# First-choice FFN stage: expert weights and biases loaded during the bidirectional stage, row loads paced by finished results

A Trainium2 kernel in raw Bass, reviewed for correctness before it was run.

## The reference

~~~python
import numpy as np
import jax
import jax.numpy as jnp
def _softmax(x, axis=-1):
    return jax.nn.softmax(x, axis=axis)
def _gelu(x):
    return jax.nn.gelu(x, approximate=True)
def _silu(x):
    return jax.nn.silu(x)
def _sigmoid(x):
    return jax.nn.sigmoid(x)
def _layernorm(x, axis=-1, eps=1e-05):
    m = jnp.mean(x, axis=axis, keepdims=True)
    v = jnp.var(x, axis=axis, keepdims=True)
    return (x - m) / jnp.sqrt(v + eps)
def _scatter_add(tgt, idx, src, axis=0):
    return tgt.at[idx].add(src)
def _segment_sum(src, seg, n):
    return jax.ops.segment_sum(src, seg, n)
kernel_name = 'mk_flamingo_gated_d2_seqx_r4_fdd3f1'
def setup_inputs(seed: int=0):
    np.random.seed(seed)
    _w = jnp.asarray
    def _rec_inputs():
        import jax
        import jax.numpy as jnp
        _rk = jax.random.key(seed)
        x = 7.22e-05 + 1 * jax.random.normal(jax.random.fold_in(_rk, 1), (32, 128, 256), jnp.float32)
        _lenS = 128 - jax.random.randint(jax.random.fold_in(_rk, 7), (32,), 0, max(1, 128 // 4) + 1, jnp.int32)
        _lenS2 = 128 - jax.random.randint(jax.random.fold_in(_rk, 8), (32,), 0, max(1, 128 // 4) + 1, jnp.int32)
        _ctx_1024P = jax.random.normal(jax.random.fold_in(_rk, 11), (32, 16, 256), jnp.float32)
        _ctx_1024c = jax.random.dirichlet(jax.random.fold_in(_rk, 511), 0.3 * jnp.ones((16,), jnp.float32), (32, 128))
        _ctx_1024t = jnp.einsum('bsk,bkd->bsd', _ctx_1024c, _ctx_1024P)
        _ctx_1024t = _ctx_1024t * jax.lax.rsqrt(jnp.mean(jnp.square(_ctx_1024t)) + 1e-12) * 0.953939
        ctx_1024 = 4.13588e-05 + 0.999923 * (_ctx_1024t + 0.3 * jax.random.normal(jax.random.fold_in(_rk, 611), (32, 128, 256), jnp.float32))
        _validS = jnp.arange(128)[None, :] < _lenS[:, None]
        _validS2 = jnp.arange(128)[None, :] < _lenS2[:, None]
        _causal = jnp.tril(jnp.ones((128, 128), dtype=bool))
        mask_BxS2_ik0 = jnp.where(jnp.broadcast_to(_validS2[:, :], (32, 128)), 0, 1).astype(jnp.int32)
        _g = jax.random.normal(jax.random.fold_in(_rk, 9001), (2, 2), jnp.float32)
        _g = jnp.sign(_g) * jnp.maximum(jnp.abs(_g), 1.0) + (_g == 0) * 1.0
        g_xattn = _g[0]
        g_ffn = _g[1]
        return (x, ctx_1024, mask_BxS2_ik0, g_xattn, g_ffn)
    x, ctx_1024, mask_BxS2_ik0, g_xattn, g_ffn = _rec_inputs()
    def _L0_xattn_setup():
        import jax, jax.numpy as jnp
        import numpy as np
        import math
        N_HEADS = 16
        HDIM = 256
        NEG_INF = -1e+20
        key = jax.random.key(seed)
        ks = jax.random.split(key, 12)
        B, Q, K, D = (4, 512, 512, 256)
        xavier = lambda k, shape: jax.random.normal(k, shape, jnp.float32) * math.sqrt(2.0 / (shape[0] + shape[1]))
        return {'query': jax.random.normal(ks[0], (B, Q, D), jnp.float32), 'key': jax.random.normal(ks[1], (B, K, D), jnp.float32), 'value': jax.random.normal(ks[2], (B, K, D), jnp.float32), 'mask': jax.random.randint(ks[3], (B, K), 0, 2, jnp.int32), 'Wq': xavier(ks[4], (D, HDIM)), 'bq': jnp.zeros((HDIM,), jnp.float32), 'Wk': xavier(ks[5], (D, HDIM)), 'bk': jnp.zeros((HDIM,), jnp.float32), 'Wv': xavier(ks[6], (D, HDIM)), 'bv': jnp.zeros((HDIM,), jnp.float32), 'Wo': xavier(ks[7], (HDIM, HDIM)), 'bo': jnp.zeros((HDIM,), jnp.float32)}
    _L0_xattn_all = _L0_xattn_setup()
    _L0_xattn_in = {k: v for k, v in _L0_xattn_all.items() if k in ('Wq', 'bq', 'Wk', 'bk', 'Wv', 'bv', 'Wo', 'bo')}
    del _L0_xattn_all
    def _L0_ffn_setup():
        import jax, jax.numpy as jnp
        import numpy as np
        B, S, H = (4, 512, 256)
        E = 8
        GS = 2
        NG = E // GS
        F = int(H * 4 * (2.0 / 3.0))
        key = jax.random.key(seed)
        ks = jax.random.split(key, 7)
        sc_h = 1.0 / np.sqrt(H)
        sc_f = 1.0 / np.sqrt(F)
        return {'x': jax.random.normal(ks[0], (B, S, H), dtype=jnp.float32), 'Wr': jax.random.normal(ks[1], (H, E), dtype=jnp.float32) * sc_h, 'br': jnp.zeros((E,), dtype=jnp.float32), 'W_up': jax.random.normal(ks[2], (NG, H, F), dtype=jnp.float32) * sc_h, 'b_up': jax.random.normal(ks[3], (NG, F), dtype=jnp.float32) * 0.01, 'W_down': jax.random.normal(ks[4], (E, F, H), dtype=jnp.float32) * sc_f, 'b_down': jax.random.normal(ks[5], (E, H), dtype=jnp.float32) * 0.01}
    _L0_ffn_all = _L0_ffn_setup()
    _L0_ffn_in = {k: v for k, v in _L0_ffn_all.items() if k in ('Wr', 'br', 'W_up', 'b_up', 'W_down', 'b_down')}
    del _L0_ffn_all
    def _L1_xattn_setup():
        import jax, jax.numpy as jnp
        import numpy as np
        B, L_ENC, L_DEC, D = (16, 128, 128, 256)
        key = jax.random.key(seed)
        k1, k2, k3, k4, k5, k6 = jax.random.split(key, 6)
        encoder_hc = jax.random.normal(k1, (B, L_ENC, D), dtype=jnp.float32)
        decoder_hq = jax.random.normal(k2, (B, L_DEC, D), dtype=jnp.float32)
        w_sim = jax.random.normal(k3, (3 * D,), dtype=jnp.float32) * 0.02
        b_sim = jax.random.normal(k4, (1,), dtype=jnp.float32) * 0.02
        W_qv = jax.random.normal(k5, (4 * D, D), dtype=jnp.float32) * 0.02
        b_qv = jax.random.normal(k6, (D,), dtype=jnp.float32) * 0.02
        return {'encoder_hc': encoder_hc, 'decoder_hq': decoder_hq, 'w_sim': w_sim, 'b_sim': b_sim, 'W_qv': W_qv, 'b_qv': b_qv}
    _L1_xattn_all = _L1_xattn_setup()
    _L1_xattn_in = {k: v for k, v in _L1_xattn_all.items() if k in ('w_sim', 'b_sim', 'W_qv', 'b_qv')}
    del _L1_xattn_all
    def _L1_ffn_setup():
        import jax, jax.numpy as jnp
        import numpy as np
        H = 256
        E = 8
        B, S = (4, 512)
        key = jax.random.key(seed)
        k1, k2, k3, k4 = jax.random.split(key, 4)
        x = jax.random.normal(k1, (B, S, H), dtype=jnp.float32)
        wg = jax.random.normal(k2, (H, E), dtype=jnp.float32) * 0.02
        W = jax.random.normal(k3, (E, H, H), dtype=jnp.float32) * 0.02
        b = jax.random.normal(k4, (E, H), dtype=jnp.float32) * 0.02
        return {'x': x, 'wg': wg, 'W': W, 'b': b}
    _L1_ffn_all = _L1_ffn_setup()
    _L1_ffn_in = {k: v for k, v in _L1_ffn_all.items() if k in ('wg', 'W', 'b')}
    del _L1_ffn_all
    return {'x': x, 'ctx_1024': ctx_1024, 'mask_BxS2_ik0': mask_BxS2_ik0, 'g_xattn': g_xattn, 'g_ffn': g_ffn, 'L0_xattn_Wq': _L0_xattn_in['Wq'], 'L0_xattn_bq': _L0_xattn_in['bq'], 'L0_xattn_Wk': _L0_xattn_in['Wk'], 'L0_xattn_bk': _L0_xattn_in['bk'], 'L0_xattn_Wv': _L0_xattn_in['Wv'], 'L0_xattn_bv': _L0_xattn_in['bv'], 'L0_xattn_Wo': _L0_xattn_in['Wo'], 'L0_xattn_bo': _L0_xattn_in['bo'], 'L0_ffn_Wr': _L0_ffn_in['Wr'], 'L0_ffn_br': _L0_ffn_in['br'], 'L0_ffn_W_up': _L0_ffn_in['W_up'], 'L0_ffn_b_up': _L0_ffn_in['b_up'], 'L0_ffn_W_down': _L0_ffn_in['W_down'], 'L0_ffn_b_down': _L0_ffn_in['b_down'], 'L1_xattn_w_sim': _L1_xattn_in['w_sim'], 'L1_xattn_b_sim': _L1_xattn_in['b_sim'], 'L1_xattn_W_qv': _L1_xattn_in['W_qv'], 'L1_xattn_b_qv': _L1_xattn_in['b_qv'], 'L1_ffn_wg': _L1_ffn_in['wg'], 'L1_ffn_W': _L1_ffn_in['W'], 'L1_ffn_b': _L1_ffn_in['b']}
def reference(x, ctx_1024, mask_BxS2_ik0, g_xattn, g_ffn, L0_xattn_Wq, L0_xattn_bq, L0_xattn_Wk, L0_xattn_bk, L0_xattn_Wv, L0_xattn_bv, L0_xattn_Wo, L0_xattn_bo, L0_ffn_Wr, L0_ffn_br, L0_ffn_W_up, L0_ffn_b_up, L0_ffn_W_down, L0_ffn_b_down, L1_xattn_w_sim, L1_xattn_b_sim, L1_xattn_W_qv, L1_xattn_b_qv, L1_ffn_wg, L1_ffn_W, L1_ffn_b):
    import jax
    import jax.numpy as jnp
    def _L0_xattn_ref(query, key, value, mask, Wq, bq, Wk, bk, Wv, bv, Wo, bo):
        import jax, jax.numpy as jnp
        import numpy as np
        import math
        N_HEADS = 16
        HDIM = 256
        NEG_INF = -1e+20
        B, Qlen, _ = query.shape
        Klen = key.shape[1]
        H = N_HEADS
        dh = HDIM // H
        scale = math.sqrt(dh)
        def heads(x):
            return x.reshape(B, x.shape[1], H, dh).transpose(0, 2, 1, 3)
        q = heads(query @ Wq + bq) / scale
        k = heads(key @ Wk + bk)
        v = heads(value @ Wv + bv)
        scores = jnp.einsum('bhqd,bhkd->bhqk', q, k)
        scores = jnp.where(mask[:, None, None, :] == 0, NEG_INF, scores)
        attn = jax.nn.softmax(scores, axis=-1)
        ctx = jnp.einsum('bhqk,bhkd->bhqd', attn, v)
        ctx = ctx.transpose(0, 2, 1, 3).reshape(B, Qlen, HDIM)
        out = ctx @ Wo + bo
        return jnp.squeeze(out, axis=1) if Qlen == 1 else out
    def _L0_ffn_ref(x, Wr, br, W_up, b_up, W_down, b_down):
        import jax, jax.numpy as jnp
        import numpy as np
        B, S, H = (4, 512, 256)
        E = 8
        GS = 2
        NG = E // GS
        F = int(H * 4 * (2.0 / 3.0))
        b, s, h = x.shape
        n_tok = b * s
        k = n_tok // E
        xf = x.reshape(n_tok, h)
        logits = xf @ Wr + br
        Sm = jax.nn.softmax(logits, axis=-1)
        G_t, idx_t = jax.lax.top_k(Sm.T, k)
        G = G_t.T
        idx = idx_t.T
        tokens = xf[idx]
        group = jnp.arange(E) // GS
        Wu = W_up[group]
        bu = b_up[group]
        mid = jax.nn.silu(jnp.einsum('keh,ehf->kef', tokens, Wu) + bu)
        out = jnp.einsum('kef,efh->keh', mid, W_down) + b_down
        y = jnp.zeros_like(xf).at[idx].add(G[..., None] * out)
        return y.reshape(b, s, h)
    def _L1_xattn_ref(encoder_hc, decoder_hq, w_sim, b_sim, W_qv, b_qv):
        import jax, jax.numpy as jnp
        import numpy as np
        B, L_ENC, L_DEC, D = (16, 128, 128, 256)
        d = encoder_hc.shape[-1]
        w1, w2, w3 = (w_sim[:d], w_sim[d:2 * d], w_sim[2 * d:])
        Sim = (encoder_hc @ w1)[:, :, None] + (decoder_hq @ w2)[:, None, :] + jnp.einsum('bid,bjd->bij', encoder_hc * w3, decoder_hq) + b_sim[0]
        A = jax.nn.softmax(Sim, axis=2)
        hq_hat = jnp.einsum('bij,bjd->bid', A, decoder_hq)
        Batt = jax.nn.softmax(jnp.max(Sim, axis=2), axis=1)
        hc_bar = jnp.einsum('bi,bid->bd', Batt, encoder_hc)[:, None, :]
        hc_hat = jnp.broadcast_to(hc_bar, encoder_hc.shape)
        feats = jnp.concatenate([encoder_hc, hq_hat, encoder_hc * hq_hat, encoder_hc * hc_hat], axis=-1)
        hcq = feats @ W_qv + b_qv
        return hcq
    def _L1_ffn_ref(x, wg, W, b):
        import jax, jax.numpy as jnp
        import numpy as np
        H = 256
        E = 8
        B, S = (4, 512)
        Bb, Ss, Hh = x.shape
        Ee = wg.shape[1]
        T = Bb * Ss
        C = T // Ee
        xt = x.reshape(T, Hh)
        logits = xt @ wg
        probs = jax.nn.softmax(logits, axis=-1)
        idx = jnp.argmax(probs, axis=-1)
        mask = jax.nn.one_hot(idx, Ee, dtype=xt.dtype)
        locations = jnp.cumsum(mask, axis=0) - mask
        mask = mask * (locations < C).astype(xt.dtype)
        gate = jnp.sum(probs * mask, axis=-1)
        loc_s = jnp.sum(locations * mask, axis=-1).astype(jnp.int32)
        loc_oh = jax.nn.one_hot(loc_s, C, dtype=xt.dtype)
        dispatch = mask[:, :, None] * loc_oh[:, None, :]
        combine = gate[:, None, None] * dispatch
        exp_in = jnp.einsum('tec,th->ech', dispatch, xt)
        exp_out = jnp.einsum('ech,efh->ecf', exp_in, W) + b[:, None, :]
        out = jnp.einsum('tec,ecf->tf', combine, exp_out)
        return out.reshape(Bb, Ss, Hh)
    x = x + jnp.tanh(g_xattn[0]) * _L0_xattn_ref(_layernorm(x, axis=-1), ctx_1024, ctx_1024, mask_BxS2_ik0, L0_xattn_Wq, L0_xattn_bq, L0_xattn_Wk, L0_xattn_bk, L0_xattn_Wv, L0_xattn_bv, L0_xattn_Wo, L0_xattn_bo)
    x = x + jnp.tanh(g_ffn[0]) * _L0_ffn_ref(_layernorm(x, axis=-1), L0_ffn_Wr, L0_ffn_br, L0_ffn_W_up, L0_ffn_b_up, L0_ffn_W_down, L0_ffn_b_down)
    x = x + jnp.tanh(g_xattn[1]) * _L1_xattn_ref(_layernorm(x, axis=-1), ctx_1024, L1_xattn_w_sim, L1_xattn_b_sim, L1_xattn_W_qv, L1_xattn_b_qv)
    x = x + jnp.tanh(g_ffn[1]) * _L1_ffn_ref(_layernorm(x, axis=-1), L1_ffn_wg, L1_ffn_W, L1_ffn_b)
    return x
_drawn_inputs = setup_inputs
def setup_inputs(seed=0):
    import zlib
    import numpy as np
    out = dict(_drawn_inputs(seed))
    spreads = {'g_ffn': (-1.0, 0.6),
     'L0_xattn_bq': (0.0, 0.292),
     'L0_xattn_bk': (0.0, 2.0),
     'L0_xattn_bv': (0.0, 0.1),
     'L0_xattn_bo': (0.0, 0.1),
     'L0_ffn_br': (0.0, 0.1)}
    factors = {'L0_ffn_b_up': 32.723, 'L0_ffn_b_down': 8.0, 'L1_xattn_b_qv': 3.224, 'L1_ffn_b': 8.0}
    for name, (base, spread) in spreads.items():
        noise = np.random.default_rng([zlib.crc32(name.encode()), seed]).standard_normal(out[name].shape)
        drawn = base * np.exp(spread * noise) if base else spread * noise
        out[name] = jnp.asarray(drawn.astype(out[name].dtype))
    for name, factor in factors.items():
        out[name] = (out[name] * factor).astype(out[name].dtype)
    return out
~~~

## The kernel before

This version passed the check below.

Parts that the change does not touch are left out, as marked.

~~~python
import numpy as np
import concourse.bass as bass
from concourse import mybir
from contextlib import ExitStack
F32 = mybir.dt.float32
BF16 = mybir.dt.bfloat16
I32 = mybir.dt.int32
ALU = mybir.AluOpType
ACT = mybir.ActivationFunctionType
AX = mybir.AxisListType
REDUCE_MAX = bass.bass_isa.ReduceOp.max
P = 128
BATCHES, SEQ, D = 32, 128, 256
TOKENS = BATCHES * SEQ
QUAD = 4
QT = QUAD * P
QUADS = TOKENS // QT
HALVES = D // P
HEADS, HD = 16, 16
EXPERTS = 8
TILES = TOKENS // P
SLOTW = 32
WIDE = D + EXPERTS
CAP = TOKENS // EXPERTS
FFN = 682
LN_EPS = 1e-5
MASKED = -4e20
PAIR_OF_ONES = 1.0019378662109375
class Semaphores:
# ... lines 30 to 33 left out
    def new(self, name):
        self.made.append(self.nc.alloc_semaphore(name))
# ... lines 36 to 46 left out
STACK = 3 * HD + 1
# ... lines 48 to 72 left out
KEY_BITS = 30
ROUNDS = KEY_BITS // 2
HIGH, LOW = 8, 7
SEG = P // EXPERTS
TOK_T = TOKENS // P
def front(nc, S, T):
    ROWS, SHIFTED, HALF = 3 * HD + 1, 3 * HD + 3, 64
    PAIRS = HEADS // 2
    AHEAD = 3
    with ExitStack() as ctx:
        sb = lambda n, s, d=F32: ctx.enter_context(nc.sbuf_tensor(n, s, d))
# ... lines 84 to 114 left out
        ps_both = [ctx.enter_context(nc.psum_tensor(f"pb_two{i}", [P, 1024], F32)) for i in range(2)]
        ps = [pair[:, i * 512:(i + 1) * 512] for pair in ps_both for i in range(2)]
        ps += [ctx.enter_context(nc.psum_tensor(f"pb{i}", [P, 512], F32)) for i in range(4, 8)]
# ... lines 118 to 146 left out
        EARLY = TILES - QUAD
# ... lines 148 to 154 left out
        END = TILES + 3
# ... lines 156 to 285 left out
        def _(pool):
            G = nc.gpsimd
# ... lines 288 to 366 left out
        def _(dve):
            V = nc.vector
            def mask_columns():
                dve.wait_ge(mask_in, 16)
                V.tensor_scalar(mask_add[:], mask_i[:], 0.0, MASKED, ALU.is_equal, ALU.mult).then_inc(added_s, 1)
                V.tensor_scalar(masked[:], mask_i[:], 0.0, None, ALU.is_equal).then_inc(chain, 1)
                dve.wait_ge(chain, 1)
                V.tensor_reduce(every[:], masked[:], AX.X, ALU.min).then_inc(chain, 1)
# ... lines 375 to 377 left out
                dve.wait_ge(chain, 4)
                V.tensor_scalar(by_key[:, 1, :], masked[:], floor[:], None, ALU.mult).then_inc(chain, 1)
            def key_columns():
                dve.wait_ge(key_ps, 1)
# ... lines 382 to 555 left out
        def _(act):
            A = nc.scalar
# ... lines 558 to 563 left out
            def high_parts(q, j, h):
                done, hi_s, out, bank = ((q_ps, hiq_s, q_out, ps_xq), (k_ps, hik_s, k_out, ps_ck))[j]
                act.wait_ge(done, 2 * q + h + 1)
                if q >= 2:
                    act.wait_ge(out[q % 2], 32 * (q // 2))
                A.activation(parts[q % 2][:, j, h, 0, :], bank[h][:], ACT.Identity, bias=bias_qk[:, j, h:h + 1]).then_inc(hi_s, 1)
            def logits_turned(q):
                act.wait_ge(lgT_ps, q + 1)
# ... lines 572 to 579 left out
            def exponentials(t, u):
# ... lines 581 to 583 left out
                A.activation(probs[t % 2 * 2 + u][:], ps_both[1][:].rearrange("p (h q) -> p h q", h=HEADS // 2), ACT.Exp,
                             bias=key_cols[:, 1, t:t + 1], scale=key_cols[:, 0, t:t + 1]).then_inc(exp_s, 1)
            act.wait_ge(bk_in, 16)
            for q in range(QUADS - 1):
# ... lines 588 to 641 left out
        def _(pe):
            M = nc.tensor
# ... lines 644 to 869 left out
                    scores(s + AHEAD, 0)
                if is_tile(s + 2):
                    max_T(s + 2)
                if is_tile(s - 1) and s > 1:
                    context(s - 1, 0)
                    context(s - 1, 1)
                if is_tile(s):
                    shifted(s, 1)
                if is_tile(s + AHEAD):
                    scores(s + AHEAD, 1)
                if s == TILES + 1:
                    more_columns(0)
                if is_tile(s - 3):
                    output(s - 3)
                if s == TILES + 1:
                    more_columns(1)
                if is_tile(s - 2):
                    turn_rows(s - 2)
                if is_tile(s - 1):
                    turn_context(s - 1)
            more_columns_back()
            pe.wait_ge(max_s, 2 * TILES)
            turn_identity(nc, S, ps[0], 17)
def running_count(nc, mask, tri, ones, ps):
    nc.tensor.matmul(ps[:, 0:EXPERTS * TOK_T], tri[:], mask, start=True, stop=True)
    return nc.tensor.matmul(ps[:, EXPERTS * TOK_T:], ones[:], mask, start=True, stop=True)
class Stage:
    def __init__(self, on_sync, on_gpsimd, on_scalar, on_vector, on_tensor, first_weights=None, clear_slots=None, small_loads=None, bulk_loads=None,
                 tables_on_gpsimd=None, tables_on_vector=None, idx_s=None, rows_out=None, cleared_s=None, found_a=None, found_d=None,
                 added=None, all_added=None, sent_s=None, stored_s=None, bias_on_vector=None, last_places=None, last_tiles=None, ones_on_vector=None,
                 weights_on_scalar=None):
        self.weights_on_scalar = weights_on_scalar
        self.on_sync, self.on_gpsimd, self.on_scalar, self.on_vector, self.on_tensor = on_sync, on_gpsimd, on_scalar, on_vector, on_tensor
        self.first_weights, self.clear_slots, self.small_loads, self.bulk_loads = first_weights, clear_slots, small_loads, bulk_loads
        self.tables_on_gpsimd, self.tables_on_vector = tables_on_gpsimd, tables_on_vector
        self.bias_on_vector = bias_on_vector
        self.last_places, self.last_tiles, self.ones_on_vector = last_places, last_tiles, ones_on_vector
        self.idx_s, self.rows_out, self.cleared_s, self.found_a, self.found_d = idx_s, rows_out, cleared_s, found_a, found_d
        self.added, self.all_added, self.sent_s, self.stored_s = added, all_added, sent_s, stored_s
class Aside:
    FIRST, EACH, REST = 0, 3, 3
    QUADS_ASIDE = QUADS - 2
    TILES = QUADS_ASIDE * QUAD
    GROUP, LOADS = (0, 1, 1, 2, 2, 2), (2, 2, 3)
    def __init__(self, nc, S, T, sem, ps, room):
        self.room, self.room_in = room, [sem(f"pa_room{i}") for i in range(3)]
        self.nc, self.w_f, self.cT, self.cw, self.banks = nc, S["w_f"], S["cT"], S["cw"], ps[4:8]
        self.w_t, self.cT_t = T["W_qv"][D:2 * D].rearrange("(h p) n -> p h n", p=P), T["ctxT"].rearrange("(h p) t -> p h t", p=P)
        self.cT_in, self.cw_ps, self.cw_s, self.ext_s = [sem(f"pa_cT{i}") for i in range(2)], sem("pa_cw_ps"), sem("pa_cw"), sem("pa_w_ext")
    def tiles_done(self, products):
        return products // 2
    def load_weights(self, sp):
        sp.dma_start(self.w_f[:, 1, :, 0:D], self.w_t).then_inc(self.room_in[0], 16)
    def load_turned(self, sp, q):
        sp.dma_start(self.cT[q % 2][:], self.cT_t[:, :, q * QT:(q + 1) * QT]).then_inc(self.cT_in[q % 2], 16)
    def load_aside(self, sp, q):
        sp.dma_start(self.room[q - 2], self.cT_t[:, :, q * QT:(q + 1) * QT]).then_inc(self.room_in[self.GROUP[q - 2]], 16)
    def products_on_tensor(self, pe, first, end):
        for m in range(first, end):
            u, h = m // 2, m % 2
            q = u // QUAD + 2
            if m == 0:
# ... lines 932 to 944 left out
def route_stage(nc, S, T, sem, sb, ps, aside):
    E, TT, N = EXPERTS, TOK_T, EXPERTS * TOK_T
# ... lines 947 to 984 left out
    ON_ACT = (1, 3, 5, 7)
# ... lines 986 to 994 left out
    shift_s, lg_s, idx_s = (sem("pc_" + n) for n in ("shift", "lg", "idx"))
    def on_sync(sp):
        sp.wait_ge(shift_s, 1)
        sp.dma_start(T["rows0"].rearrange("(t p) d -> p t d", p=P)[:, :, WIDE:ROW0], affine[:]).then_inc(out_s, 16)
        sp.wait_ge(sc_s, 1)
        sp.dma_start(T["rows0"].rearrange("(t p) d -> p t d", p=P)[:, :, D:WIDE], score[:]).then_inc(out_s, 16)
    def clear_slots(sp):
        sp.dma_start(T["slots"].rearrange("(t p) d -> p t d", p=P),
                     S["zero"][:].unsqueeze(1).broadcast_to([P, TOKENS // P, ROW1])).then_inc(cleared_s, 16)
    def on_gpsimd(pool):
        nc.gpsimd.iota(diff_i[:], [[-1, P]], base=P, channel_multiplier=1).then_inc(iota_s, 1)
        nc.gpsimd.iota(shift_i[:, 0:HIGH], [[-2, HIGH]], base=2 * HIGH - 2, channel_multiplier=0).then_inc(iota_s, 1)
# ... lines 1007 to 1030 left out
        pool.wait_ge(iota_s, 8)
        nc.gpsimd.tensor_scalar(place_half[:], place[:], 0.5, None, ALU.add).then_inc(iota_s, 1)
    def on_scalar(act, weights_out):
        copied = 0
        weights_out(act)
        act.wait_ge(sub_s, 1)
        nc.scalar.activation(score[:, last, :], score[:, last, :], ACT.Exp).then_inc(ex_s, 1)
        act.wait_ge(keyT_s, 1)
        nc.scalar.activation(keys[:], ps_k[:, 0:2 * P], ACT.Copy).then_inc(key_s, 1)
# ... lines 1040 to 1065 left out
    def on_vector(dve, ones_of_ffn):
        V = nc.vector
        over = lambda m: m.unsqueeze(2).broadcast_to([P, QUAD, E])
        rest = score[:, last, :]
        V.tensor_tensor(rest, S["x1"][:, last, D:WIDE], over(affine[:, last, 0]), ALU.mult).then_inc(lg_s, 1)
        dve.wait_ge(lg_s, 1)
        V.tensor_tensor(rest, rest, S["br"][:].unsqueeze(1).broadcast_to([P, QUAD, E]), ALU.add).then_inc(lg_s, 1)
        V.scalar_tensor_tensor(affine[:, last, 1], S["moments"][:, last, 0], -1.0, affine[:, last, 0], ALU.mult, ALU.mult).then_inc(shift_s, 1)
        dve.wait_ge(lg_s, 2)
        V.tensor_reduce(tmax[:], rest, AX.X, ALU.max).then_inc(lg_s, 1)
# ... lines 1076 to 1083 left out
        dve.wait_ge(iota_s, 6)
        V.tensor_scalar(diff_i[:], diff_i[:], E - 1, None, ALU.bitwise_and).then_inc(bit_s, 1)
        V.tensor_tensor(bit_i[:], one_i[:], shift_i[:], ALU.logical_shift_left).then_inc(bit_s, 1)
        dve.wait_ge(bit_s, 2)
        V.tensor_scalar(same[:], diff_i[:], 0.0, None, ALU.is_equal).then_inc(bit_s, 1)
        V.tensor_copy(bit_f[:], bit_i[:]).then_inc(bit_s, 1)
        dve.wait_ge(bit_s, 4)
# ... lines 1091 to 1094 left out
        def first_candidates(i):
            for c in range(3):
                V.tensor_scalar(cand[i % 2][:, c:c + 1], bit_f[:, i:i + 1], c + 1.0, None, ALU.mult).then_inc(cand_s, 1)
            V.tensor_scalar(cand[i % 2][:, 3:4], bit_f[:, i:i + 1], -3.0, 0.5, ALU.mult, ALU.add).then_inc(cand_s, 1)
        def search_round(i, keys_of, last):
            dve.wait_ge(cand_s, candidates(i))
            if i >= 2:
# ... lines 1102 to 1106 left out
            if last:
                V.tensor_scalar(below[:], cand[i % 2][:, 0:1], -1.0, None, ALU.add).then_inc(base_s, 1)
            else:
                V.tensor_tensor(base[:], cand[i % 2][:], moves[:, i, 1, :], ALU.add).then_inc(base_s, 1)
            if i == 0:
                V.tensor_scalar(low_i[:], keys[:].bitcast(I32), (1 << 2 * LOW) - 1, None, ALU.bitwise_and).then_inc(split_s, 1)
            if i == 1:
                dve.wait_ge(split_s, 3)
                V.tensor_copy(low[:], low_i[:]).then_inc(split_s, 1)
            if i == 2:
                V.tensor_scalar(high_w[:], high[:], float(1 << 2 * LOW), None, ALU.mult).then_inc(split_s, 1)
            if i == HIGH - 1:
                dve.wait_ge(cnta_s, HIGH - 1)
# ... lines 1120 to 1135 left out
        dve.wait_ge(key_s, 1)
        V.tensor_scalar(high_i[:], keys[:].bitcast(I32), 2 * LOW, None, ALU.logical_shift_right).then_inc(split_s, 1)
        dve.wait_ge(split_s, 1)
        V.tensor_copy(high[:], high_i[:]).then_inc(split_s, 1)
# ... lines 1140 to 1159 left out
        V.tensor_tensor(above[:], s_et, thr_et, ALU.is_gt).then_inc(cmp_s, 1)
        def ranks(ps_c, done):
            tot = ps_c[:, N:]
            V.tensor_tensor_scan(scan[:].rearrange("p e t -> p (e t)"), S["keep"][:].rearrange("p e t -> p (e t)"), tot, 0.0,
                                 ALU.mult, ALU.add).then_inc(scan_s, 1)
            dve.wait_ge(scan_s, done + 1)
            V.tensor_tensor(scan[:], scan[:], tot.rearrange("p (e t) -> p e t", e=E), ALU.subtract).then_inc(rank_s, 1)
            dve.wait_ge(rank_s, done + 1)
            V.tensor_tensor(rank[:], scan[:], ps_c[:, 0:N].rearrange("p (e t) -> p e t", e=E), ALU.add).then_inc(rank_s, 1)
            dve.wait_ge(rank_s, done + 2)
        dve.wait_ge(cnt1_s, 1)
        dve.wait_ge(tab_s, 5)
# ... lines 1172 to 1197 left out
        for g in range(2):
            V.tensor_scalar(reach[:, g, :], ramp[:], start_col[:, g:g + 1], None, ALU.is_ge).then_inc(step_s, 1)
        first_two, others = slice(0, 2), slice(2, E)
        tiles_behind(first_two)
# ... lines 1202 to 1230 left out
    def last_places(dve):
# ... lines 1232 to 1235 left out
        nc.vector.scalar_tensor_tensor(S["idx"][:, 3::2, :], inside[:, 3::2, :], 0.5, tiles[:, 3::2, :], ALU.mult, ALU.add).then_inc(idx_s, 1)
    def on_tensor(pe):
        turn_identity(nc, S, ps[7], idle_turns["scores"])
        pe.wait_ge(sc_s, 1)
# ... lines 1240 to 1287 left out
def expert_choice_stage(nc, S, T, sem, sb, ps, route):
    MT = -(-FFN // P)
    LAST = FFN - (MT - 1) * P
    ST = CAP // P
# ... lines 1292 to 1305 left out
    ORDER = (0, 2, 1, 3)
# ... lines 1307 to 1324 left out
    def expert(sp, e):
# ... lines 1326 to 1329 left out
        for c in (0, 2):
            at = half_of(c, 0).start
            sp.dma_start(w_dn[i][at:at + LAST, MT - 1, :], T["W_down"][e, (MT - 1) * P:]).then_inc(dn_in[i], 16)
            sp.dma_start(w_dn[i][at + LAST:at + LAST + 1, MT - 1, :], T["b_down"][e:e + 1]).then_inc(dn_in[i], 16)
    def first_weights(sp, e):
        group(sp, e)
        expert(sp, e)
    def on_sync(sp, behind):
        for e in range(1, EXPERTS):
            if e >= 2:
# ... lines 1340 to 1342 left out
            if e in behind:
                behind[e](sp)
    def on_gpsimd(pool):
        def gather(e):
            if e >= 2:
                pool.wait_ge(xg_s, (e - 1) * ST)
                pool.wait_ge(gate_s, e - 1)
            pool.wait_ge(route.idx_s, e + 1 if e < 2 else 4)
            for c in range(ST):
                pool.indirect_dma_start(
                    out=rows[e % 2][:, c, :], out_offset=None, in_=T["rows0"],
                    in_offset=bass.IndirectOffsetOnAxis(ap=S["idx"][:, e, c:c + 1], axis=0)).then_inc(rows_in[e % 2][c], 16)
        def add(e):
            for j, c in enumerate(ORDER):
                pool.wait_ge(y_s, e * ST + j + 1)
                if e and j == 0:
                    pool.wait_ge(added, e * 16 * ST)
                pool.indirect_dma_start(
                    out=T["resid"], out_offset=bass.IndirectOffsetOnAxis(ap=S["idx"][:, e, c:c + 1], axis=0),
                    in_=y[e % 2][:, c, :], in_offset=None, compute_op=ALU.add).then_inc(added, 16)
        pool.wait_ge(route.rows_out, 32)
        pool.wait_ge(S["x1_out"], 16 * TILES // 2)
# ... lines 1365 to 1372 left out
    def ones_on_vector(dve):
        for i in range(2):
            nc.vector.memset(mid[i][MT - 1][:], 1.0).then_inc(one_s, 1)
    def on_vector(dve, between, tables):
        def normalise(e):
            i = e % 2
# ... lines 1379 to 1397 left out
        def prepare(e):
# ... lines 1399 to 1405 left out
            if e >= 2:
                dve.wait_ge(y_s, (e - 1) * ST)
            nc.vector.tensor_scalar(gate[i][:], rows[i][:, :, D + e], S["tanh_g"][:, 2:3], None, ALU.mult).then_inc(gate_s, 1)
        normalise(0)
        prepare(0)
        normalise(1)
        for e in range(EXPERTS):
# ... lines 1413 to 1417 left out
            for j, c in enumerate(ORDER):
                dve.wait_ge(y_ps, e * ST + j + 1)
                if e >= 2 and j == 0:
                    dve.wait_ge(added, (e - 1) * 16 * ST)
                nc.vector.tensor_scalar(y[e % 2][:, c, :], here(c), gate[e % 2][:, c:c + 1], None, ALU.mult).then_inc(y_s, 1)
            between(dve, e)
    def on_scalar(act):
        def turned_half(j):
            act.wait_ge(t_ps, j + 1)
# ... lines 1427 to 1429 left out
        def first_expert():
            turned_half(0)
            act.wait_ge(b_in[0], 48)
            for j in range(2):
                for m in range(MT):
                    k = j * MT + m
                    act.wait_ge(u_ps, k + 1)
                    if m < MT - 1:
                        nc.scalar.activation(mid[0][m][:, columns(j)], ps_u[k % 4][:, columns(j)], ACT.Silu, bias=b_up[0][:, m:m + 1]).then_inc(mid_s, 1)
                    else:
                        at = half_of(2 * j, LAST)
# ... lines 1441 to 1550 left out
MORE = 2 * EXPERTS
DROPPED = 2 * TOKENS
def bidirectional_stage(nc, S, T, sem, sb, ps, route, ffn, aside):
    E = EXPERTS
# ... lines 1555 to 1606 left out
    FIRST, LAST = -2, QUADS + 3
    WEIGHED = 7
# ... lines 1609 to 1625 left out
    def small_loads(sp):
        sp.dma_start(w_sim[:], T["w_sim"].rearrange("(w h p) -> p w h", p=P, h=HALVES), allow_slow_non_contiguous=True).then_inc(w_s, 16)
        sp.dma_start(b_sim[:], T["b_sim"].partition_broadcast(P)).then_inc(w_s, 16)
        sp.dma_start(b_qv[:, 0:D], T["b_qv"].partition_broadcast(P)).then_inc(w_s, 16)
    def bulk_loads(sp):
        load_c(sp, 0)
        for i in (0, 2, 3):
            sp.dma_start(w_f[:, i, :, 0:D], T["W_qv"][i * D:(i + 1) * D].rearrange("(h p) n -> p h n", p=P)).then_inc(wf_s, 16)
    def on_sync(sp, aside_loads):
        sp.wait_ge(ffn.added, ffn.all_added)
        sp.dma_start(x_in[0][:, 0:2, :], x_t[:, 0:2, :]).then_inc(x_in_s[0], 16)
# ... lines 1637 to 1656 left out
    def tables_on_gpsimd(pool):
        G = nc.gpsimd
# ... lines 1659 to 1666 left out
    def on_gpsimd(pool):
        G = nc.gpsimd
# ... lines 1669 to 1709 left out
    def tables_on_vector(dve):
        V = nc.vector
# ... lines 1712 to 1719 left out
        V.tensor_copy(w1_wide[:], w_sim[:, 0, :].unsqueeze(2).broadcast_to([P, HALVES, SLOTW])).then_inc(mid_s, 1)
    def weights_on_scalar(act):
        at = 4 * HALVES * E
        nc.scalar.activation(w_f[:, :, :, D:WIDE], S["more_w"][:, 0:at].rearrange("p (i h e) -> p i h e", i=4, h=HALVES),
                             ACT.Copy).then_inc(aside.ext_s, 1)
        nc.scalar.activation(b_qv[:, D:WIDE], S["more_w"][:, at:], ACT.Copy).then_inc(aside.ext_s, 1)
    def on_vector(dve):
        V = nc.vector
        LINKS = WEIGHED
# ... lines 1729 to 1762 left out
        def context_rows(q):
            dve.wait_ge(hc_ps, q + 1)
            dve.wait_ge(vinv_s, q + 1)
            V.tensor_scalar(hc_row[:], ps_hc, v_inv[:], None, ALU.mult).then_inc(hrow_s, 1)
        def residual(q, t):
            n = q * QUAD + t
# ... lines 1769 to 1826 left out
        def weigh(u):
# ... lines 1828 to 1833 left out
            link(u, 6, V.reciprocal(gate[:], tsum[:]))
            V.tensor_scalar(rows[:, tiles_of(u), D + 2], gate[:], S["tanh_g"][:, 3:4], None, ALU.mult).then_inc(chain, 1)
        def put(u):
            dve.wait_ge(cnt_ps, u + 1)
# ... lines 1838 to 1847 left out
            dve.wait_ge(slot_s, 3 * u + 3)
            V.tensor_scalar(dest[:, tiles_of(u), 0], slot[:], float(DROPPED), None, ALU.add).then_inc(dest_s, 1)
        for s in range(FIRST, LAST):
            if s == FIRST:
# ... lines 1852 to 1918 left out
    def on_scalar(act):
        A = nc.scalar
# ... lines 1921 to 1928 left out
        for s in range(FIRST, LAST):
# ... lines 1930 to 1944 left out
            if is_quad(s):
                act.wait_ge(vtop_s, s + 1)
                if s >= 1:
                    act.wait_ge(batt_ps, s)
                A.activation(v_exp[:], ps_v, ACT.Exp, bias=v_top[:], accum_out=v_sum[:]).then_inc(vexp_s, 1)
            if is_quad(s + 1):
                normalise(s + 1, range(1, QUAD if s + 1 > 1 else 2))
# ... lines 1952 to 1960 left out
            if is_quad(s + 1):
# ... lines 1962 to 1965 left out
                for h in range(HALVES if s >= 0 else 1):
                    A.activation(encW[:, h, :], ps_e[h][:], ACT.Identity, bias=w_sim[:, 1, h:h + 1], scale=w_sim[:, 2, h:h + 1]).then_inc(encW_s, 1)
            if is_quad(s + 1):
                if s >= 1:
# ... lines 1970 to 1996 left out
    def on_tensor(pe):
        M = nc.tensor
# ... lines 1999 to 2114 left out
                turn_identity(nc, S, ps_hq[0], idle_turns["weights"])
            if is_quad(s):
                keys_across(s)
                if s == 0:
                    turn_identity(nc, S, ps_hq[0], idle_turns["back"])
                columns_back(s)
            if s == QUADS:
                count(s - 2)
            if is_quad(s - 1):
                out(s - 1, 2)
            if is_quad(s + 1):
                turn(s + 1)
            if is_quad(s):
                context(s)
            if is_quad(s - 2) and s != QUADS:
                count(s - 2)
            if is_quad(s):
                queries(s)
                context_back(s)
            if is_quad(s - 1):
                out(s - 1, 3)
    return Stage(on_sync, on_gpsimd, on_scalar, on_vector, on_tensor, small_loads=small_loads, bulk_loads=bulk_loads,
                 tables_on_gpsimd=tables_on_gpsimd, tables_on_vector=tables_on_vector,
                 bias_on_vector=bias_on_vector, weights_on_scalar=weights_on_scalar,
                 sent_s=sent_s, stored_s=stored_s)
def first_choice_stage(nc, S, T, sem, sb, ps, bidir, aside):
    ST, WARM = CAP // P, 12
    two = lambda n, s, d=F32: [sb(f"{n}{i}", s, d) for i in range(2)]
    rows, xn = [sb(f"g_rows{i}", [P, ST, ROW1]) for i in range(EXPERTS)], [sb(f"g_xn{i}", [P, ST, D]) for i in range(3)]
    rT = two("g_rT", [P, HALVES, CAP])
    w = S["w_1"] + [sb(f"g_w{i}", [P, HALVES, D]) for i in range(4, EXPERTS)]
    bias = S["b_1"] + [sb(f"g_b{i}", [P, D]) for i in range(4, EXPERTS)]
    yb = two("g_yb", [P, ST, D])
    idx = [sb(f"g_idx{i}", [P, ST], I32) for i in range(EXPERTS)]
    sent = sem("pg_sent")
    in_s = [sem(f"pg_in{i}") for i in range(4)]
    second_s, others_s, others_in = sem("pg_rest"), aside.room_in[0], 16 * (aside.LOADS[0] + 1)
    late_s = {4: aside.room_in[1], 6: aside.cT_in[0]}
    late_in = {4: 16 * (aside.LOADS[1] + 6), 6: 16 * (QUADS // 2 + 6)}
    place = lambda e, c: ps[(4, 6, 5, 7)[c] if e == 0 else 4 + e % 2 * 2 + c // 2][:, c % 2 * D:(c % 2 + 1) * D]
    turned = lambda e, j: ST + 2 * (e - 1) + j + 1
    xn_s, t_ps, rT_s, y_ps, yb_s, y_s, idx_s = (sem("pg_" + n) for n in ("xn", "t_ps", "rT", "y_ps", "yb", "y", "idx"))
    slots_t = T["slots"].rearrange("(c p) d -> p c d", p=P)
    def loaded(engine, e):
        if e < 4:
            engine.wait_ge(in_s[e], 48)
        else:
            engine.wait_ge(late_s[e // 2 * 2], late_in[e // 2 * 2])
    def weights(sp, e):
        done = in_s[e] if e < 4 else late_s[e // 2 * 2]
        sp.dma_start(w[e][:], T["W1"][e].rearrange("(h p) n -> p h n", p=P)).then_inc(done, 16)
        sp.dma_start(bias[e][:], T["b1"][e].partition_broadcast(P)).then_inc(done, 16)
    def first_weights(sp):
        for e in range(4):
            weights(sp, e)
    def on_sync(sp):
        sp.wait_ge(bidir.sent_s, 16 * TILES)
        sp.dma_start(rows[0][:, 0:1, :], slots_t[:, 0:1, :]).then_inc(in_s[0], 16)
        sp.dma_start(rows[0][:, 1:2, :], slots_t[:, 1:2, :]).then_inc(second_s, 16)
        sp.dma_start(rows[0][:, 2:ST, :], slots_t[:, 2:ST, :]).then_inc(others_s, 16)
        for e in range(1, 4):
            sp.dma_start(rows[e][:], slots_t[:, e * ST:(e + 1) * ST, :]).then_inc(in_s[e], 16)
        for e in range(4, EXPERTS):
            weights(sp, e)
            sp.dma_start(rows[e][:], slots_t[:, e * ST:(e + 1) * ST, :]).then_inc(late_s[e // 2 * 2], 16)
    def on_gpsimd(pool):
        pool.drain()
        pool.wait_ge(bidir.stored_s, 16 * QUADS)
        for e in range(EXPERTS):
            for c in range(ST):
                pool.wait_ge(idx_s, min(c, 2) + 1 if e == 0 else e + 3)
                pool.wait_ge(y_s, e * ST + c + 1)
                pool.indirect_dma_start(out=T["out"], out_offset=bass.IndirectOffsetOnAxis(ap=idx[e][:, c:c + 1], axis=0),
                                        in_=rows[e][:, c, 0:D], in_offset=None,
                                        bounds_check=TOKENS - 1, oob_is_err=False).then_inc(sent, 16)
        pool.drain()
        pool.wait_ge(sent, 16 * ST * EXPERTS)
    def on_scalar(act):
        def norm(e, first, end):
            loaded(act, e)
            if e == 1:
                act.wait_ge(xn_s, ST + first)
            if e >= 3:
                act.wait_ge(t_ps, ST if e == 3 else turned(e - 3, 1))
            for c in range(first, end):
                nc.scalar.activation(xn[e % 3][:, c, :], rows[e][:, c, 0:D], ACT.Identity, bias=rows[e][:, c, D:D + 1],
                                     scale=rows[e][:, c, D + 1:D + 2]).then_inc(xn_s, 1)
        def turned_out(e, j):
            act.wait_ge(t_ps, turned(e, j))
            if e >= 2:
                act.wait_ge(y_ps, (e - 2) * ST + 2 * j + 2)
            nc.scalar.activation(rT[e % 2][:, :, 2 * j * P:2 * (j + 1) * P], ps[e % 2 * 2 + j][:].rearrange("p (h t) -> p h t", h=HALVES),
                                 ACT.Copy).then_inc(rT_s, 1)
        for c in range(ST):
            act.wait_ge(t_ps, c + 1)
# ... lines 2210 to 2212 left out
        for e in range(1, EXPERTS):
            for j in range(2):
                turned_out(e, j)
                if e + 1 < EXPERTS:
                    norm(e + 1, 2 * j, 2 * j + 2)
    def on_vector(dve):
        def norm(e, c):
            if e == 0:
                dve.wait_ge(*((in_s[0], 48), (second_s, 16), (others_s, others_in), (others_s, others_in))[c])
            else:
                loaded(dve, e)
# ... lines 2224 to 2229 left out
        def result(e, c):
            nc.vector.scalar_tensor_tensor(rows[e][:, c, 0:D], yb[e % 2][:, c, :], rows[e][:, c, D + 2:D + 3],
                                           rows[e][:, c, 0:D], ALU.mult, ALU.add).then_inc(y_s, 1)
        def chunk(e, c):
            dve.wait_ge(y_ps, e * ST + c + 1)
            nc.vector.tensor_tensor(yb[e % 2][:, c, :], place(e, c), bias[e][:], ALU.add).then_inc(yb_s, 1)
            dve.wait_ge(yb_s, e * ST + c + 1)
            result(e, c)
        def pair(e, j):
            dve.wait_ge(y_ps, e * ST + 2 * j + 2)
            nc.vector.tensor_tensor(yb[e % 2][:, 2 * j:2 * j + 2, :], ps[4 + e % 2 * 2 + j][:].rearrange("p (c d) -> p c d", c=2),
                                    bias[e][:].unsqueeze(1).broadcast_to([P, 2, D]), ALU.add).then_inc(yb_s, 2)
            dve.wait_ge(yb_s, e * ST + 2 * j + 2)
            for c in (2 * j, 2 * j + 1):
# ... lines 2244 to 2257 left out
        for e in range(1, EXPERTS):
            pair(e, 0)
            pair(e, 1)
            if e + 1 < EXPERTS:
                index(e + 1, 0, ST)
    def on_tensor(pe):
        def turn_chunk(c):
            pe.wait_ge(xn_s, c + 1)
# ... lines 2266 to 2273 left out
        def product_of_first(c):
            pe.wait_ge(rT_s, c + 1)
            if c == 0:
                pe.wait_ge(in_s[0], 48)
            product(0, c)
        def turn(e, j):
            pe.wait_ge(xn_s, e * ST + 2 * j + 2)
            pe.wait_ge(rT_s, 2 + j + 1 if e == 1 else 2 * j + 2 if e == 2 else turned(e - 2, j))
            for h in range(HALVES):
                for c in (2 * j, 2 * j + 1):
                    ins = nc.tensor.transpose(ps[e % 2 * 2 + j][:, (2 * h + c % 2) * P:(2 * h + c % 2 + 1) * P], xn[e % 3][:, c, h * P:(h + 1) * P],
                                              S["ident"][:])
            ins.then_inc(t_ps, 1)
        def pair(e, j):
            pe.wait_ge(rT_s, turned(e, j))
            if j == 0:
                loaded(pe, e)
            if e >= 2:
                pe.wait_ge(yb_s, (e - 2) * ST + 2 * j + 2)
            if e == 1:
                pe.wait_ge(yb_s, 2 * j + 2)
            for c in (2 * j, 2 * j + 1):
                product(e, c)
        pe.wait_ge(bidir.sent_s, 16 * TILES)
        turn_identity(nc, S, ps[7], WARM)
        turn_chunk(0)
        turn_chunk(1)
        product_of_first(0)
        turn_chunk(2)
        product_of_first(1)
        turn_chunk(3)
        product_of_first(2)
        turn(1, 0)
        product_of_first(3)
        turn(1, 1)
        for e in range(1, EXPERTS):
            pair(e, 0)
            if e + 1 < EXPERTS:
                turn(e + 1, 0)
            pair(e, 1)
            if e + 1 < EXPERTS:
                turn(e + 1, 1)
    return Stage(on_sync, on_gpsimd, on_scalar, on_vector, on_tensor, first_weights=first_weights)
def behind_attention(nc, S, T):
    with ExitStack() as ctx:
        sem = S["sem"]
        def keep(name, count, shape, dtype=F32):
            S[name] = [ctx.enter_context(nc.sbuf_tensor(f"k_{name}{i}", shape, dtype)) for i in range(count)]
        def keep_one(name, shape, dtype=F32):
            S[name] = ctx.enter_context(nc.sbuf_tensor("k_" + name, shape, dtype))
        keep_one("idx", [P, EXPERTS, CAP // P], I32)
        keep_one("w_f", [P, 4, HALVES, WIDE])
        keep_one("w_sim", [P, 3, HALVES])
        keep_one("w1_wide", [P, HALVES, SLOTW])
        keep_one("b_sim", [P, 1])
        keep_one("minus_one", [P, P])
        keep_one("b_qv", [P, WIDE])
        keep("c_in", 1, [P, QUAD, D])
        keep("cT", 2, [P, HALVES, QT])
        for name in ("rev", "base"):
            keep_one(name + "_i", [P, QUAD, EXPERTS], I32)
            keep_one(name, [P, QUAD, EXPERTS])
        keep_one("tok_i", [P, TILES], I32)
        keep_one("seen", [P, EXPERTS])
        keep_one("cw", [P, TILES, D + MORE])
        ps = [ctx.enter_context(nc.psum_tensor(f"pc{i}", [P, 512], F32)) for i in range(8)]
        with ExitStack() as part:
            sb = lambda n, s, d=F32: part.enter_context(nc.sbuf_tensor(n, s, d))
            room = [sb(n, [P, QUAD, D]) for n in ("xg0", "xg1", "y0", "y1")] + [sb(f"gT{i}", [P, HALVES, CAP]) for i in range(2)]
            S["xg"], S["y"], S["gT"] = room[0:2], room[2:4], room[4:6]
            as_turned = [m[:].rearrange("p (h a) d -> p h (a d)", h=HALVES) for m in room[0:4]] + [m[:] for m in room[4:6]]
            aside = Aside(nc, S, T, sem, ps, as_turned)
            route = route_stage(nc, S, T, sem, sb, ps, aside)
            ffn = expert_choice_stage(nc, S, T, sem, sb, ps, route)
        with ExitStack() as part:
            sb = lambda n, s, d=F32: part.enter_context(nc.sbuf_tensor(n, s, d))
            S["w_1"], S["b_1"] = [sb(f"w_1{i}", [P, HALVES, D]) for i in range(4)], [sb(f"b_1{i}", [P, D]) for i in range(4)]
            bidir = bidirectional_stage(nc, S, T, sem, sb, ps, route, ffn, aside)
        with ExitStack() as part:
            sb = lambda n, s, d=F32: part.enter_context(nc.sbuf_tensor(n, s, d))
            sb("under_w_1", [P, 4 * (HALVES + 1) * D])
            last = first_choice_stage(nc, S, T, sem, sb, ps, bidir, aside)
        block = ctx.enter_context(nc.Block())
        def store_residual(sp):
            for q in range(QUADS):
                tiles = slice(q * QUAD, (q + 1) * QUAD)
                sp.dma_start(T["resid"].rearrange("(t p) d -> p t d", p=P)[:, tiles, :], S["x1"][:, tiles, 0:D]).then_inc(S["resid_out"], 16)
        @block.sync
        def _(sp):
            aside.load_weights(sp)
            for q in range(2, QUADS):
                aside.load_aside(sp, q)
            route.on_sync(sp)
            bidir.small_loads(sp)
            ffn.first_weights(sp, 0)
            store_residual(sp)
            for q in (0, 1):
                aside.load_turned(sp, q)
            ffn.first_weights(sp, 1)
            ffn.on_sync(sp, {4: route.clear_slots, 5: bidir.bulk_loads})
            bidir.on_sync(sp, {4: last.first_weights})
            last.on_sync(sp)
        @block.gpsimd
        def _(pool):
            route.on_gpsimd(pool)
            bidir.tables_on_gpsimd(pool)
            ffn.on_gpsimd(pool)
            bidir.on_gpsimd(pool)
            last.on_gpsimd(pool)
        @block.scalar
        def _(act):
            route.on_scalar(act, bidir.weights_on_scalar)
            ffn.on_scalar(act)
            bidir.on_scalar(act)
            last.on_scalar(act)
        @block.vector
        def _(dve):
            route.on_vector(dve, ffn.ones_on_vector)
            ffn.on_vector(dve, bidir.bias_on_vector, bidir.tables_on_vector)
            bidir.on_vector(dve)
            last.on_vector(dve)
        @block.tensor
        def _(pe):
            route.on_tensor(pe)
            ffn.on_tensor(pe)
            bidir.on_tensor(pe)
            last.on_tensor(pe)
def program(nc, T):
    with ExitStack() as ctx:
        def keep(name, shape, dtype=F32):
            return ctx.enter_context(nc.sbuf_tensor("s_" + name, shape, dtype))
        S = {name: keep(name, shape, dtype) for name, shape, dtype in (
# ... lines 2406 to 2414 left out
def kernel(**inputs):
# ... lines 2416 to 2435 left out
    for name, a in laid.items():
        a = np.ascontiguousarray(a)
        arrays["in_" + name] = a
        T[name] = nc.dram_tensor("in_" + name, a.shape, mybir.dt.from_np(a.dtype), kind="ExternalInput").ap()
    for name, shape, dtype in (
# ... lines 2441 to 2443 left out
        T[name] = nc.dram_tensor("scratch_" + name, shape, dtype, kind="Internal").ap()
    T["out"] = nc.dram_tensor("result", (TOKENS, D), F32, kind="ExternalOutput").ap()
# ... lines 2446 to 2449 left out
~~~

## The change

The eight expert matrices and seven of the eight biases of the last stage now sit in a region reserved under both the bidirectional stage and the last stage. `all_weights` fetches them from inside `bidir.on_sync`, so their traffic hides behind attention work. After the slots are sent, the sync queue only has to fetch `rows[e]` and the last bias. From expert 2 on, each row load waits for the first result of expert e-2, so the row loads do not crowd the result scatters.

~~~diff
--- before.py
+++ after.py
@@ -896,10 +896,10 @@
 class Stage:
     def __init__(self, on_sync, on_gpsimd, on_scalar, on_vector, on_tensor, first_weights=None, clear_slots=None, small_loads=None, bulk_loads=None,
                  tables_on_gpsimd=None, tables_on_vector=None, idx_s=None, rows_out=None, cleared_s=None, found_a=None, found_d=None,
                  added=None, all_added=None, sent_s=None, stored_s=None, bias_on_vector=None, last_places=None, last_tiles=None, ones_on_vector=None,
-                 weights_on_scalar=None):
-        self.weights_on_scalar = weights_on_scalar
+                 weights_on_scalar=None, all_weights=None):
+        self.weights_on_scalar, self.all_weights = weights_on_scalar, all_weights
         self.on_sync, self.on_gpsimd, self.on_scalar, self.on_vector, self.on_tensor = on_sync, on_gpsimd, on_scalar, on_vector, on_tensor
         self.first_weights, self.clear_slots, self.small_loads, self.bulk_loads = first_weights, clear_slots, small_loads, bulk_loads
         self.tables_on_gpsimd, self.tables_on_vector = tables_on_gpsimd, tables_on_vector
         self.bias_on_vector = bias_on_vector
@@ -2141,10 +2141,9 @@
     ST, WARM = CAP // P, 12
     two = lambda n, s, d=F32: [sb(f"{n}{i}", s, d) for i in range(2)]
     rows, xn = [sb(f"g_rows{i}", [P, ST, ROW1]) for i in range(EXPERTS)], [sb(f"g_xn{i}", [P, ST, D]) for i in range(3)]
     rT = two("g_rT", [P, HALVES, CAP])
-    w = S["w_1"] + [sb(f"g_w{i}", [P, HALVES, D]) for i in range(4, EXPERTS)]
-    bias = S["b_1"] + [sb(f"g_b{i}", [P, D]) for i in range(4, EXPERTS)]
+    w, bias = S["w_1"], S["b_1"] + [sb("g_b_last", [P, D])]
     yb = two("g_yb", [P, ST, D])
     idx = [sb(f"g_idx{i}", [P, ST], I32) for i in range(EXPERTS)]
     sent = sem("pg_sent")
     in_s = [sem(f"pg_in{i}") for i in range(4)]
@@ -2159,25 +2158,26 @@
         if e < 4:
             engine.wait_ge(in_s[e], 48)
         else:
             engine.wait_ge(late_s[e // 2 * 2], late_in[e // 2 * 2])
-    def weights(sp, e):
-        done = in_s[e] if e < 4 else late_s[e // 2 * 2]
-        sp.dma_start(w[e][:], T["W1"][e].rearrange("(h p) n -> p h n", p=P)).then_inc(done, 16)
-        sp.dma_start(bias[e][:], T["b1"][e].partition_broadcast(P)).then_inc(done, 16)
-    def first_weights(sp):
-        for e in range(4):
-            weights(sp, e)
+    def load_bias(sp, e):
+        sp.dma_start(bias[e][:], T["b1"][e].partition_broadcast(P)).then_inc(in_s[e] if e < 4 else late_s[e // 2 * 2], 16)
+    def all_weights(sp):
+        for e in range(EXPERTS):
+            sp.dma_start(w[e][:], T["W1"][e].rearrange("(h p) n -> p h n", p=P)).then_inc(in_s[e] if e < 4 else late_s[e // 2 * 2], 16)
+            if e + 1 < EXPERTS:
+                load_bias(sp, e)
     def on_sync(sp):
         sp.wait_ge(bidir.sent_s, 16 * TILES)
         sp.dma_start(rows[0][:, 0:1, :], slots_t[:, 0:1, :]).then_inc(in_s[0], 16)
         sp.dma_start(rows[0][:, 1:2, :], slots_t[:, 1:2, :]).then_inc(second_s, 16)
         sp.dma_start(rows[0][:, 2:ST, :], slots_t[:, 2:ST, :]).then_inc(others_s, 16)
-        for e in range(1, 4):
-            sp.dma_start(rows[e][:], slots_t[:, e * ST:(e + 1) * ST, :]).then_inc(in_s[e], 16)
-        for e in range(4, EXPERTS):
-            weights(sp, e)
-            sp.dma_start(rows[e][:], slots_t[:, e * ST:(e + 1) * ST, :]).then_inc(late_s[e // 2 * 2], 16)
+        for e in range(1, EXPERTS):
+            if e >= 2:
+                sp.wait_ge(y_s, (e - 2) * ST + 1)
+            sp.dma_start(rows[e][:], slots_t[:, e * ST:(e + 1) * ST, :]).then_inc(in_s[e] if e < 4 else late_s[e // 2 * 2], 16)
+            if e + 1 == EXPERTS:
+                load_bias(sp, e)
     def on_gpsimd(pool):
         pool.drain()
         pool.wait_ge(bidir.stored_s, 16 * QUADS)
         for e in range(EXPERTS):
@@ -2312,9 +2312,9 @@
                 turn(e + 1, 0)
             pair(e, 1)
             if e + 1 < EXPERTS:
                 turn(e + 1, 1)
-    return Stage(on_sync, on_gpsimd, on_scalar, on_vector, on_tensor, first_weights=first_weights)
+    return Stage(on_sync, on_gpsimd, on_scalar, on_vector, on_tensor, all_weights=all_weights)
 def behind_attention(nc, S, T):
     with ExitStack() as ctx:
         sem = S["sem"]
         def keep(name, count, shape, dtype=F32):
@@ -2346,13 +2346,13 @@
             route = route_stage(nc, S, T, sem, sb, ps, aside)
             ffn = expert_choice_stage(nc, S, T, sem, sb, ps, route)
         with ExitStack() as part:
             sb = lambda n, s, d=F32: part.enter_context(nc.sbuf_tensor(n, s, d))
-            S["w_1"], S["b_1"] = [sb(f"w_1{i}", [P, HALVES, D]) for i in range(4)], [sb(f"b_1{i}", [P, D]) for i in range(4)]
+            S["w_1"], S["b_1"] = [sb(f"w_1{i}", [P, HALVES, D]) for i in range(EXPERTS)], [sb(f"b_1{i}", [P, D]) for i in range(EXPERTS - 1)]
             bidir = bidirectional_stage(nc, S, T, sem, sb, ps, route, ffn, aside)
         with ExitStack() as part:
             sb = lambda n, s, d=F32: part.enter_context(nc.sbuf_tensor(n, s, d))
-            sb("under_w_1", [P, 4 * (HALVES + 1) * D])
+            sb("under_w_1", [P, (EXPERTS * HALVES + EXPERTS - 1) * D])
             last = first_choice_stage(nc, S, T, sem, sb, ps, bidir, aside)
         block = ctx.enter_context(nc.Block())
         def store_residual(sp):
             for q in range(QUADS):
@@ -2370,9 +2370,9 @@
             for q in (0, 1):
                 aside.load_turned(sp, q)
             ffn.first_weights(sp, 1)
             ffn.on_sync(sp, {4: route.clear_slots, 5: bidir.bulk_loads})
-            bidir.on_sync(sp, {4: last.first_weights})
+            bidir.on_sync(sp, {4: last.all_weights})
             last.on_sync(sp)
         @block.gpsimd
         def _(pool):
             route.on_gpsimd(pool)
~~~

## The check

The check is the build for the chip, then a run in the instruction-level simulator with its race detector on. The run must end, and the outputs must be finite and agree with the reference within bounds. The ways it can end:

A. it passes
B. a data race: two accesses to the same memory (SBUF, PSUM or DRAM) that nothing orders, a PSUM bank conflict among them
C. a semaphore race: a wait that different increments can meet, or an increment or clear that is not ordered with a wait and can change what the wait sees
D. deadlock or hang: instructions wait on each other for ever, whether the build finds the cycle, the simulator stops, or the run times out
E. NaN or inf turns up in an output or on the way
F. wrong values: finite, but they differ from the reference by more than the check allows
G. a read of memory that was never written or still holds another tile's data, or an access out of bounds
H. the build refuses the kernel: no space, an operand or instruction that the hardware rules do not allow, or a check of the builder such as low-precision accumulation
I. the chip stops the program with an error

## The review, before the run

**Semaphores of the late experts (highest risk).** `late_s = {4: aside.room_in[1], 6: aside.cT_in[0]}` is unchanged, but the time of its increments has moved.
- Before, the w and bias loads of experts 4 to 7 were issued after `sp.wait_ge(bidir.sent_s, 16 * TILES)`. By then every context load had long been consumed.
- Now `{4: last.all_weights}` issues them in the middle of `bidir.on_sync`.

`room_in[1]` looks safe. Its two aside loads (q = 3, 4) are consumed by products during the route stage. `bidir.on_sync` starts behind `sp.wait_ge(ffn.added, ffn.all_added)`.

`cT_in[0]` does not look safe.
- `load_turned` increments `cT_in[q % 2]`. The threshold `16 * (QUADS // 2 + 6)` counts four context loads on index 0: q = 0, 2, 4, 6.
- Only q = 0 is issued ahead of the stage, by `for q in (0, 1)`. The others must come from `bidir.on_sync`, because `cT` has two buffers. Load 6 overwrites the buffer of quad 4.
- At trip 4, load 6 has at best just been issued, and perhaps not even that. The semaphore stands near 48, and the consumer of quad 6 must wait for 64.
- `all_weights` adds 16 each for w[6], bias[6] and w[7]. One of these lifts 48 to 64 with the context of quad 6 absent.

Issue order on the sync queue does not repair this. The Trainium skill, "DMA: Bandwidth & Descriptors", says completion is not FIFO and that two DMAs in flight on one semaphore can pass a wait early. The kernel itself uses separate semaphores wherever a partial wait matters (`cT_in` by parity; `in_s[0]`, `second_s`, `others_s`). The loop body of `bidir.on_sync` is not shown, so the exact position of load 6 is inferred.

**Final counts.** All totals match.
- `in_s[e]` gets w, bias and rows, which is 48.
- `late_s[4]` gets 2 + 6 loads.
- `late_s[6]` gets 4 + w6, b6, w7, rows6, rows7, b7, which is 10 loads or 160.

**Deadlock from pacing.** `loaded(4)` also needs rows[5], which waits for `y_s` >= 13, the first result of expert 3.
- On the scalar engine `turned_out(3, 0)` precedes `norm(4, 0, 2)`. On the tensor engine `pair(3, 0)` precedes `turn(4, 0)`. On the vector engine `pair(3, 0)` precedes `index(4, 0, ST)`. So 13 is reached.
- `loaded(6)` needs rows[7] and bias[7], behind `y_s` >= 21. The same order at expert 5 delivers it.
- Experts 2 and 3 wait for 1 and 5, which need only rows 0 and 1.

**SBUF reuse.** Each w takes 2 KiB per partition and each bias 1 KiB, so the region is 16 + 7 = 23 KiB.
- `under_w_1` has the same size, `(EXPERTS * HALVES + EXPERTS - 1) * D` floats, and the same allocation order.
- The region lies over the 24 KiB of `room` (xg, y, gT). Their last readers are ordered before `ffn.added`.
- `rows`, `xn` and `rT` keep their offsets relative to the bidirectional buffers.
- `g_b_last`, `yb` and `idx` now fall where the late weights used to be written after `sent_s`. Their writers are also ordered after `sent_s`.
- Bidirectional buffers move up 11 KiB, away from `y`, which the add DMAs read last.

**Space.** The last stage is unchanged at 24 KiB for these tensors. The bidirectional stage grows by 11 KiB. Leaving one bias out suggests the limit was counted, but the total is not visible.

**Shapes and numerics.** `w` has eight entries and `bias` has 7 + 1. The arithmetic is unchanged.

**Least trusted place:** `late_s[6]` on `aside.cT_in[0]`, incremented by `all_weights` while context loads and their waits are still open.

Chances: A 20%, B 9%, C 60%, D 3%, E 1%, F 2%, G 1%, H 4%, I 0%.

Forecast: C.

## The result

The version failed with a semaphore race.

~~~text
SemaphoreRace: SP (I-5517) increments semaphore 105:pa_cT0 from 48 to 64 and is not ordered after PE (I-9799)'s wait for it >= 48, which can be met by SP (I-5488) (incremented it to 48) and also by this update: on hardware the wait may pass after either.
~~~

## The repair

A later version passed the same check. Against the failing version:

~~~diff
--- before.py
+++ after.py
@@ -2142,20 +2142,20 @@
     two = lambda n, s, d=F32: [sb(f"{n}{i}", s, d) for i in range(2)]
     rows, xn = [sb(f"g_rows{i}", [P, ST, ROW1]) for i in range(EXPERTS)], [sb(f"g_xn{i}", [P, ST, D]) for i in range(3)]
     rT = two("g_rT", [P, HALVES, CAP])
     w, bias = S["w_1"], S["b_1"] + [sb("g_b_last", [P, D])]
     yb = two("g_yb", [P, ST, D])
     idx = [sb(f"g_idx{i}", [P, ST], I32) for i in range(EXPERTS)]
     sent = sem("pg_sent")
     in_s = [sem(f"pg_in{i}") for i in range(4)]
     second_s, others_s, others_in = sem("pg_rest"), aside.room_in[0], 16 * (aside.LOADS[0] + 1)
-    late_s = {4: aside.room_in[1], 6: aside.cT_in[0]}
-    late_in = {4: 16 * (aside.LOADS[1] + 6), 6: 16 * (QUADS // 2 + 6)}
+    late_s = {4: aside.room_in[1], 6: sem("pg_late")}
+    late_in = {4: 16 * (aside.LOADS[1] + 6), 6: 16 * 6}
     place = lambda e, c: ps[(4, 6, 5, 7)[c] if e == 0 else 4 + e % 2 * 2 + c // 2][:, c % 2 * D:(c % 2 + 1) * D]
     turned = lambda e, j: ST + 2 * (e - 1) + j + 1
     xn_s, t_ps, rT_s, y_ps, yb_s, y_s, idx_s = (sem("pg_" + n) for n in ("xn", "t_ps", "rT", "y_ps", "yb", "y", "idx"))
     slots_t = T["slots"].rearrange("(c p) d -> p c d", p=P)
     def loaded(engine, e):
         if e < 4:
             engine.wait_ge(in_s[e], 48)
         else:
             engine.wait_ge(late_s[e // 2 * 2], late_in[e // 2 * 2])
~~~

## Why

**The fault.** `late_s = {4: aside.room_in[1], 6: aside.cT_in[0]}` makes the last stage borrow `cT_in[0]` for experts 6 and 7. That semaphore, `pa_cT0`, already counts context loads: `load_turned` increments `self.cT_in[q % 2]`. The threshold `16 * (QUADS // 2 + 6)` shows the intended sum. With `QUADS` = 8 there are four even quads (0, 2, 4, 6) and six late-expert loads, 160 in all.

Before the change the borrowing was harmless. The weight and bias loads of experts 4 to 7 were issued in `last.on_sync`, behind `sp.wait_ge(bidir.sent_s, 16 * TILES)`. What `first_weights` issued at trip 4 of `bidir.on_sync` covered only experts 0 to 3, each on its own `in_s[e]`.

The change issues `all_weights` at that same place, `{4: last.all_weights}`. Its loop now increments `late_s[6]` three times there: w[6], bias[6] and w[7].

**How the message comes about.**
- Context loads lift `pa_cT0` to 16 (quad 0), 32 (quad 2) and 48 (quad 4). The third increment is I-5488, so by this count it is quad 4's load.
- I-9799 on the tensor engine waits for >= 48, by the same count for quad 4's context.
- I-5517, later on SP, lifts 48 to 64. It is most likely w[6], the first load of `all_weights` on this semaphore.
- Nothing orders I-5517 behind I-9799's wait, so its counts can help to meet it.

A context load cannot well be I-5517. Quad 6's load overwrites `cT[0]`, so a guard on quad 4's reader should hold it, and that would order it after the wait. The same reasoning puts quad 6's load after w[6] in SP's order. The wait for quad 6, >= 64 by the count, would then be met by w[6] alone. One report is printed, so this second failure was not seen in a run.

**The repair.** `6: sem("pg_late")` gives experts 6 and 7 a semaphore of their own. `6: 16 * 6` drops the four context loads from the sum. The six that remain are w[6], bias[6], w[7], rows[6], rows[7] and bias[7].

This is a cure. No expert load touches `pa_cT0` any more, so, with quad 6's load held behind quad 4's reader as inferred above, 48 means that quad 4 has landed. The only wait shown on `pg_late` asks for the full total, so it matters in no way which load lands first. Both changed lines are needed: the old threshold of 160 would never be reached with six increments of 16.

The repair leaves `late_s[4]` on `aside.room_in[1]`, and that version passed. So the other borrowed semaphores, the larger weight region, the shifted buffers and the `y_s` pacing need no change for this check.

**Not settled.** Most of the body of `bidir.on_sync` is left out, so the identity of I-5517 and the place of quad 6's load are inferred.

## On a chip

Yes, it could do harm on a chip. The Trainium skill, "DMA: Bandwidth & Descriptors", says the engines of one DMA finish independently, and that two DMAs in flight on one semaphore can let a wait pass before the earlier one has fully landed; here quad 4's products could read part of `cT[0]` before its load arrives. If quad 6's load follows w[6], as inferred from the code, its wait could also pass on weight traffic and give finite wrong values; neither was run on a chip.

## The review in hindsight

The review was right. The step that decided it was "`late_s = {4: aside.room_in[1], 6: aside.cT_in[0]}` is unchanged, but the time of its increments has moved". From an untouched line and the move of `all_weights` to trip 4 it reached the semaphore, the loads at fault and the step "One of these lifts 48 to 64", which is the increment the tool printed.

It chose a different wait. It worked out the wait for 64, quad 6's, while the tool reported the wait for >= 48, quad 4's. For the tool's report on the earlier wait it is enough that quad 4's wait has not been ordered before w[6]. The review also left open whether load 6 had been issued by trip 4, "and perhaps not even that". The buffer reuse it cites, "Load 6 overwrites the buffer of quad 4", together with the lack of order the tool reports, points to load 6 coming later.

Its finding that `room_in[1]` looks safe is borne out by the repair, which keeps that semaphore and passes.

## What to carry to other kernels

When a load moves earlier, look up the semaphore it increments and list every wait on that semaphore that can still be open at the new place. Matching final totals say nothing about waits for intermediate values. For a semaphore borrowed from an earlier stage, check that the borrower's first increment is ordered after the owner's last wait. If that order is lost, give the moved loads a semaphore of their own and recount the threshold.
